# A change to a kernel

A Trainium2 kernel in Tile. Each change is traced through the code before it is run; then its result is given, and at the end why.

## The inputs

From the reference program:

~~~python
kernel_name = 'mk_cond_seq_d2_seqx_r4_11c476'
~~~

The reference program's inputs, by name, type and shape:

~~~text
x: float32 [64, 64, 256]
cond_1024: float32 [64, 256]
mask_BxSxSx11_ik0: int32 [64, 64, 64, 11]
L0_cond_W_self: float32 [256, 512]
L0_cond_b_self: float32 [256]
L0_cond_w_bias: float32 [11]
L0_cond_b_bias: float32 []
L0_cond_Wq: float32 [2, 256, 256]
L0_cond_bq: float32 [2, 256]
L0_cond_Wk: float32 [2, 256, 256]
L0_cond_bk: float32 [2, 256]
L0_cond_Wout: float32 [2, 16, 16, 256]
L0_cond_bout: float32 [2, 256]
L1_cond_Wqkv: float32 [256, 768]
L1_cond_bqkv: float32 [768]
L1_cond_Wproj: float32 [256, 256]
L1_cond_bproj: float32 [256]
L1_cond_W1: float32 [256, 1024]
L1_cond_b1: float32 [1024]
L1_cond_W2: float32 [1024, 256]
L1_cond_b2: float32 [256]
L1_cond_Wt: float32 [256, 1536]
L1_cond_bt: float32 [1536]
L1_cond_g1: float32 [256]
L1_cond_be1: float32 [256]
L1_cond_g2: float32 [256]
L1_cond_be2: float32 [256]
~~~

## The kernel

This version passes the check below.

~~~python
from contextlib import ExitStack
import concourse.bass as bass
import concourse.tile as tile
from concourse import mybir
from concourse.bass import ds, ts
from concourse.masks import make_identity
from concourse._compat import with_exitstack
F32 = mybir.dt.float32
I32 = mybir.dt.int32
AF = mybir.ActivationFunctionType
ALU = mybir.AluOpType
AX = mybir.AxisListType
PSUM = bass.MemoryType.PSUM
DRAM = bass.MemoryType.DRAM
P = 128
B, N, D = 64, 64, 256
H, HD = 16, 16
M = 20
L = 11
MLP = 1024
GB = 8
GT = GB * N
NG = B // GB
NT = GT // P
NEG = -9000000000000000.0
EPS = 1e-5
SCALE = 0.25
_COLS = [
    ("b_self", 2), ("bq0", 2), ("bq1", 2), ("bk0", 2), ("bk1", 2),
    ("bq", 2), ("bk", 2), ("bv", 2), ("bproj", 2), ("b1", 8), ("b2", 2), ("bt", 12),
    ("g1", 2), ("be1", 2), ("g2", 2), ("be2", 2),
]
COL = {}
NCOL = 0
for _n, _c in _COLS:
    COL[_n] = NCOL
    NCOL += _c
@with_exitstack
def graph_attention_then_dit_block(
    ctx: ExitStack,
    tc: tile.TileContext,
    x: bass.AP,
    x_t: bass.AP,
    cond: bass.AP,
    adj: bass.AP,
    adj_t: bass.AP,
    vecs: bass.AP,
    w_self: bass.AP,
    w_bias: bass.AP,
    b_bias: bass.AP,
    wq: bass.AP,
    wk: bass.AP,
    wout: bass.AP,
    bout: bass.AP,
    wqkv: bass.AP,
    wproj: bass.AP,
    w1: bass.AP,
    w2: bass.AP,
    wt: bass.AP,
    out: bass.AP,
):
    nc = tc.nc
    ctx.enter_context(tc.manual_schedule())
    const = ctx.enter_context(tc.tile_pool(name="const", bufs=1))
    wpool = ctx.enter_context(tc.tile_pool(name="weights", bufs=1))
    gp = ctx.enter_context(tc.tile_pool(name="group", bufs=1))
    two = ctx.enter_context(tc.tile_pool(name="two", bufs=2))
    small = ctx.enter_context(tc.tile_pool(name="small", bufs=2))
    dram = ctx.enter_context(tc.tile_pool(name="scratch", bufs=2, space=DRAM))
    ps = ctx.enter_context(tc.tile_pool(name="ps", bufs=1, space=PSUM))
    def unit(name):
        return gp.tile([P, 512], F32, tag="u", name=name, bufs=8)
    turn = [0]
    ring = [4]
    def bank(name):
        turn[0] = (turn[0] + 1) % ring[0]
        return ps.tile([P, 512], F32, tag=f"s{turn[0]}", name=name)
    def pair(which, name):
        return ps.tile([P, 2, 512], F32, tag=which, name=name)
    class Group:
        pass
    groups = [Group() for _ in range(NG)]
    def load_x(g):
        G = groups[g]
        G.x = two.tile([P, NT, D], F32, tag="x_g", name="x_g")
        nc.sync.dma_start(G.x, x[ts(g, GT), :].rearrange("(j p) f -> p j f", p=P))
    def load_xT(g):
        G = groups[g]
        G.xT = gp.tile([P, 2, GT], F32, tag="xT", name="xT")
        nc.sync.dma_start(G.xT, x_t[:, ts(g, GT)].rearrange("(c p) t -> p c t", p=P))
    def load_adj(g):
        G = groups[g]
        G.adj = []
        for src in (adj[ts(g, GT), 0 : M * L], adj_t[ts(g, GT), :]):
            a_d = two.tile([P, NT, M * L], I32, tag="a_d", name="a_d")
            nc.sync.dma_start(a_d, src.rearrange("(j p) c -> p j c", p=P))
            G.adj.append(a_d)
    def load_w(name, src, k, n, eng):
        t = wpool.tile([P, k, n], F32, tag=name, name=name)
        eng.dma_start(t, src.rearrange("(k p) n -> p k n", p=P))
        return t
    load_x(0)
    w_self_sb = load_w("w_self", w_self[0:D], 2, D, nc.scalar)
    vec = const.tile([P, NCOL], F32, name="vec")
    nc.scalar.dma_start(vec, vecs)
    cond_sb = unit("cond_sb")
    nc.sync.dma_start(cond_sb[0:B, 0:D], cond)
    w_self_q = unit("w_self_q").rearrange("p (k n) -> p k n", k=2)
    nc.sync.dma_start(w_self_q, w_self[D : 2 * D].rearrange("(k p) n -> p k n", p=P))
    load_xT(0)
    load_adj(0)
    wb = const.tile([P, L], F32, name="wb")
    nc.gpsimd.dma_start(wb, w_bias.partition_broadcast(P))
    bb = const.tile([P, 1], F32, name="bb")
    nc.gpsimd.dma_start(bb, b_bias.partition_broadcast(P))
    bout_sb = const.tile([4 * M, 2 * D], F32, name="bout_sb")
    nc.gpsimd.dma_start(bout_sb, bout.partition_broadcast(4 * M))
    wk_sb = [load_w(f"wk{d}", wk[d], 2, D, nc.scalar) for d in range(2)]
    wq_sb = [load_w(f"wq{d}", wq[d], 2, D, nc.scalar) for d in range(2)]
    wout_sb = load_w("wout", wout, 2, 2 * D, nc.scalar)
    def col(name, c):
        return vec[:, COL[name] + c : COL[name] + c + 1]
    ident = const.tile([P, P], F32, name="ident")
    make_identity(nc, ident)
    hmask = const.tile([P, 8], F32, name="hmask")
    nc.gpsimd.memset(hmask, SCALE)
    nc.gpsimd.affine_select(
        out=hmask, in_=hmask, pattern=[[-HD, 8]], compare_op=ALU.is_ge, fill=0.0, base=0, channel_multiplier=1
    )
    nc.gpsimd.affine_select(
        out=hmask, in_=hmask, pattern=[[HD, 8]], compare_op=ALU.is_ge, fill=0.0, base=HD - 1, channel_multiplier=-1
    )
    hmask4 = const.tile([P, 4], F32, name="hmask4")
    nc.gpsimd.tensor_tensor(hmask4, hmask[:, 0:4], hmask[:, 4:8], ALU.add)
    mhalf = const.tile([P, 2], F32, name="mhalf")
    nc.gpsimd.memset(mhalf, -0.5)
    vblk = const.tile([6 * M, GB, 3, 6 * HD], F32, name="vblk")
    nc.gpsimd.memset(vblk, 0.0)
    v1 = [const.tile([P, 2, 2, 8, 2, HD], F32, name=f"v1_{i}") for i in range(2)]
    for t in v1:
        nc.gpsimd.memset(t, 0.0)
    siluT = const.tile([P, 2, B], F32, name="siluT")
    qwT = const.tile([P, 2, B], F32, name="qwT")
    gate = const.tile([P, 4, B], F32, name="gate")
    amp1 = const.tile([P, 2, B], F32, name="amp1")
    off1 = const.tile([P, 2, B], F32, name="off1")
    amp2 = const.tile([P, 2, B], F32, name="amp2")
    off2 = const.tile([P, 2, B], F32, name="off2")
    def conditioning_of_self():
        pc = bank("pc")
        for c in range(2):
            nc.tensor.transpose(pc[:, ts(c, B)], cond_sb[0:B, ts(c, P)], ident[0:B, 0:B])
        condT = unit("condT")[:, 0 : 2 * B].rearrange("p (c b) -> p c b", c=2)
        nc.vector.tensor_copy(condT, pc[:, 0 : 2 * B].rearrange("p (c b) -> p c b", c=2))
        nc.scalar.activation(siluT, condT, AF.Silu)
        pq = bank("pqw")
        for c in range(2):
            for k in range(2):
                nc.tensor.matmul(
                    pq[:, ts(c, B)], w_self_q[:, k, ts(c, P)], condT[:, k, :], start=(k == 0), stop=(k == 1)
                )
        nc.vector.tensor_copy(qwT, pq[:, 0 : 2 * B].rearrange("p (c b) -> p c b", c=2))
    tp_of = {}
    def time_projection(t):
        wt_sb = unit("wt_sb").rearrange("p (k n) -> p k n", k=2)
        nc.sync.dma_start(wt_sb, wt[:, ts(t, 2 * P)].rearrange("(k p) n -> p k n", p=P))
        pt = bank("pt")
        for c in range(2):
            for k in range(2):
                nc.tensor.matmul(pt[:, ts(c, B)], wt_sb[:, k, ts(c, P)], siluT[:, k, :], start=(k == 0), stop=(k == 1))
        if t % 3 == 2:
            dst = gate[:, ts(t // 3, 2), :]
        else:
            dst = unit("tp")[:, 0 : 2 * B].rearrange("p (c b) -> p c b", c=2)
        c0 = COL["bt"] + 2 * t
        nc.vector.tensor_tensor(
            dst, pt[:, 0 : 2 * B].rearrange("p (c b) -> p c b", c=2),
            vec[:, c0 : c0 + 2].unsqueeze(2).to_broadcast([P, 2, B]), ALU.add,
        )
        tp_of[t] = dst
        if t % 3 == 1:
            amp, off, g_, be_ = ((amp1, off1, "g1", "be1"), (amp2, off2, "g2", "be2"))[t // 3]
            shift, scale = tp_of[t - 1], tp_of[t]
            for c in range(2):
                nc.vector.tensor_scalar(amp[:, c, :], scale[:, c, :], 1.0, col(g_, c), ALU.add, ALU.mult)
                nc.vector.tensor_scalar(off[:, c, :], scale[:, c, :], 1.0, col(be_, c), ALU.add, ALU.mult)
                nc.vector.tensor_tensor(off[:, c, :], off[:, c, :], shift[:, c, :], ALU.add)
    def nonzero_rows(g):
        G = groups[g]
        rs = small.tile([P, NT], F32, tag="rs", name="rs", bufs=1)
        nc.vector.tensor_reduce(rs, G.x, AX.X, ALU.add)
        nz = small.tile([P, NT], F32, tag="nz", name="nz", bufs=1)
        nc.vector.tensor_scalar(nz, rs, 0.0, None, ALU.not_equal)
        nzd = dram.tile([GT], F32, tag="nzd", name="nzd")
        nc.sync.dma_start(nzd.rearrange("(j p) -> p j", p=P), nz)
        G.nzb = gp.tile([P, GT], F32, tag="nzb", name="nzb")
        nc.sync.dma_start(G.nzb, nzd.partition_broadcast(P))
    def self_features(g, c):
        G = groups[g]
        if c == 0:
            G.sfT = two.tile([P, 2, GT], F32, tag="sfT", name="sfT")
            G.kv = gp.tile([P, 2, GB * M], F32, tag="kv", name="kv")
        tq = gp.tile([P, GT], F32, tag="tq", name="tq")
        nc.gpsimd.tensor_tensor(
            tq.rearrange("p (b n) -> p b n", n=N), G.nzb.rearrange("p (b n) -> p b n", n=N),
            qwT[:, c, ts(g, GB)].unsqueeze(2).to_broadcast([P, GB, N]), ALU.mult,
        )
        pf = bank("pf")
        for k in range(2):
            nc.tensor.matmul(pf, w_self_sb[:, k, ts(c, P)], G.xT[:, k, :], start=(k == 0), stop=(k == 1))
        nc.vector.scalar_tensor_tensor(G.sfT[:, c, :], pf, col("b_self", c), tq, ALU.add, ALU.add)
        nc.gpsimd.tensor_copy(
            G.kv[:, c, :].rearrange("p (b m) -> p b m", m=M),
            G.sfT[:, c, :].rearrange("p (b n) -> p b n", n=N)[:, :, 0:M],
        )
    def mask_step(g, i):
        G = groups[g]
        rows = NT * M
        d, what = divmod(i, 3)
        if i == 0:
            G.cnt = small.tile([P, 2 * rows], F32, tag="cnt", name="cnt", bufs=1)
            G.vb = small.tile([P, 2 * rows], F32, tag="vb", name="vb", bufs=1)
        a3 = G.adj[d].rearrange("p j (m l) -> p (j m) l", l=L) if d < 2 else None
        if d < 2 and what == 0:
            nc.vector.tensor_reduce(G.cnt[:, ts(d, rows)], a3, AX.X, ALU.add)
        elif d < 2 and what == 1:
            nc.vector.tensor_tensor(a3.bitcast(F32), a3, wb.unsqueeze(1).to_broadcast([P, rows, L]), ALU.mult)
        elif d < 2:
            nc.vector.tensor_reduce(G.vb[:, ts(d, rows)], a3.bitcast(F32), AX.X, ALU.add)
        else:
            G.keep = small.tile([P, 2, NT, M], F32, tag="keep", name="keep")
            keep_f = G.keep.rearrange("p d j m -> p (d j m)")
            nc.vector.tensor_scalar(keep_f, G.cnt, 0.0, None, ALU.is_gt)
            G.term = small.tile([P, 2, NT, M], F32, tag="term", name="term")
            term_f = G.term.rearrange("p d j m -> p (d j m)")
            nc.vector.tensor_scalar(term_f, keep_f, -1.0, -NEG, ALU.add, ALU.mult)
            nc.vector.scalar_tensor_tensor(term_f, G.vb, bb, term_f, ALU.add, ALU.add)
    def graph_v(g, h2):
        G = groups[g]
        if h2 == 0:
            G.vd = dram.tile([GB * M, 2 * D], F32, tag="vd", name="vd")
        pv = bank("pv")
        for k in range(2):
            nc.tensor.matmul(
                pv[0 : 4 * M, :], G.kv[:, k, ts(h2, 4 * M)], wout_sb[:, k, :], start=(k == 0), stop=(k == 1)
            )
        v_sb = small.tile([4 * M, 2 * D], F32, tag="v_sb", name="v_sb", bufs=1)
        nc.vector.tensor_tensor(v_sb, pv[0 : 4 * M, :], bout_sb, ALU.add)
        nc.sync.dma_start(G.vd[ts(h2, 4 * M), :], v_sb)
    def graph_v_spread(g):
        src = groups[g].vd.rearrange("(b m) (d f) -> d m b f", m=M, d=2)
        for r in range(3):
            n = (6 if r == 0 else 5) * HD
            first = 0 if r == 0 else (6 + 5 * (r - 1)) * HD
            for d in range(2):
                nc.sync.dma_start(vblk[ds((2 * r + d) * M, M), :, r, 0:n], src[d][:, :, ds(first, n)])
    def graph_k(g, d):
        G = groups[g]
        if d == 0:
            G.kT = gp.tile([P, NT, 2, 2, 2 * M], F32, tag="kT", name="kT")
        pk = bank("pk")
        for c in range(2):
            for k in range(2):
                nc.tensor.matmul(
                    pk[:, ts(c, GB * M)], wk_sb[d][:, k, ts(c, P)], G.kv[:, k, :], start=(k == 0), stop=(k == 1)
                )
        for c in range(2):
            nc.scalar.activation(
                G.kT[:, :, d, c, :], pk[:, ts(c, GB * M)].rearrange("p (j r) -> p j r", j=NT), AF.Identity,
                bias=col(f"bk{d}", c),
            )
    def graph_q(g, d, c):
        G = groups[g]
        if d == 0 and c == 0:
            G.qT = gp.tile([P, 2, 2, GT], F32, tag="qT", name="qT")
        pq = bank("pqT")
        for k in range(2):
            nc.tensor.matmul(pq, wq_sb[d][:, k, ts(c, P)], G.sfT[:, k, :], start=(k == 0), stop=(k == 1))
        nc.scalar.activation(G.qT[:, d, c, :], pq, AF.Identity, bias=col(f"bq{d}", c))
    class Tile:
        pass
    def graph_keys(g, j):
        G = groups[g]
        G.kblk = getattr(G, "kblk", {})
        kblk = G.kblk[j] = two.tile([P, 2, 2, 2, 4 * M], F32, tag="kblk", name="kblk")
        nc.gpsimd.tensor_tensor(
            kblk.rearrange("p d c s (h m) -> p (d c s) h m", h=4),
            G.kT[:, j].rearrange("p d c (s m) -> p (d c s) m", s=2).unsqueeze(2).to_broadcast([P, 8, 4, M]),
            hmask4.unsqueeze(1).unsqueeze(3).to_broadcast([P, 8, 4, M]), ALU.mult,
        )
    def graph_scores(g, j, which):
        G = groups[g]
        t = Tile()
        t.g, t.j = g, j
        t.pa = pair(which, "pa")
        kblk = G.kblk[j]
        for d in range(2):
            for c in range(2):
                for r in range(2):
                    for s in range(2):
                        nc.tensor.matmul(
                            t.pa[ts(s, N), r, ds((2 * d + c) * 4 * M, 4 * M)],
                            G.qT[ts(r, 64), d, c, ds(j * P + s * N, N)],
                            kblk[ts(r, 64), d, c, s, :], start=True, stop=True,
                        )
        return t
    def graph_masked(t):
        G, j = groups[t.g], t.j
        t.w = two.tile([P, H, 2, M], F32, tag="w", name="w")
        for d in range(2):
            nc.vector.tensor_tensor(
                t.w[:, :, d, :].rearrange("p (r h) m -> p r h m", r=2),
                t.pa[:, :, ts(d, 8 * M)].rearrange("p r (h m) -> p r h m", h=8),
                G.keep[:, d, j, :].unsqueeze(1).unsqueeze(1).to_broadcast([P, 2, 8, M]), ALU.mult,
            )
        nc.gpsimd.tensor_tensor(t.w, t.w, G.term[:, :, j, :].unsqueeze(1).to_broadcast([P, H, 2, M]), ALU.add)
    def graph_exp(t):
        wf = t.w.rearrange("p h d m -> p (h d) m")
        mx = small.tile([P, 2 * H], F32, tag="mx", name="mx")
        nc.vector.tensor_reduce(mx, wf, AX.X, ALU.max)
        nc.vector.tensor_tensor(wf, wf, mx.unsqueeze(2).to_broadcast([P, 2 * H, M]), ALU.subtract)
        nc.scalar.activation(wf, wf, AF.Exp)
    def graph_normal(t):
        wf = t.w.rearrange("p h d m -> p (h d) m")
        sm = small.tile([P, 2 * H], F32, tag="sm", name="sm")
        nc.vector.tensor_reduce(sm, wf, AX.X, ALU.add)
        nc.vector.reciprocal(sm, sm)
        nc.gpsimd.tensor_tensor(wf, wf, sm.unsqueeze(2).to_broadcast([P, 2 * H, M]), ALU.mult)
    def graph_turned(t):
        wT = t.wT = gp.tile([6 * M, 6, P], F32, tag="wT", name="wT")
        pa, pb = bank("pwa"), bank("pwb")
        for i in range(6):
            nh = 3 if i < 5 else 1
            nc.tensor.transpose(
                (pa if i < 4 else pb)[0 : 2 * nh * M, ts(i % 4, P)],
                t.w[:, ds(3 * i, nh)].rearrange("p h d m -> p (h d m)"), ident,
            )
        nc.scalar.copy(wT[:, 0:4, :], pa[0 : 6 * M, :].rearrange("p (i t) -> p i t", i=4))
        nc.scalar.copy(wT[:, 4, :], pb[0 : 6 * M, 0:P])
        nc.scalar.copy(wT[0 : 2 * M, 5, :], pb[0 : 2 * M, ts(1, P)])
    def graph_output(t, po):
        G, j, wT = groups[t.g], t.j, t.wT
        for c in range(2):
            nc.tensor.matmul(
                po[:, ts(c, P)], G.sfT[:, c, ts(j, P)], ident, start=(c == 0), stop=False, skip_group_check=True
            )
        for i in range(6):
            nh = 3 if i < 5 else 1
            for s in range(2):
                nc.tensor.matmul(
                    po[ts(s, N), ds(i * 3 * HD, nh * HD)], wT[0 : 2 * nh * M, i, ts(s, N)],
                    vblk[0 : 2 * nh * M, 2 * j + s, 0:nh, ts(i, HD)],
                    start=False, stop=(i == 5), skip_group_check=True,
                )
        if j == 0:
            G.x1 = two.tile([P, NT, D], F32, tag="x1", name="x1")
        nc.vector.scalar_tensor_tensor(G.x1[:, j, :], po[:, 0:D], 0.0, G.x[:, j, :], ALU.max, ALU.add)
    def norm_stats(key, xs, j):
        if j % 2 == 0:
            key.mv = getattr(key, "mv", {})
            key.mv[j // 2] = small.tile([P, 2, 2], F32, tag="mv", name="mv", bufs=3)
        st = small.tile([P, 6], F32, tag="st", name="st")
        nc.vector.bn_stats(st, xs[:, j, :])
        nc.vector.bn_aggr(key.mv[j // 2][:, j % 2, :], st)
    def norm_rstd(key, j2):
        key.rstd = small.tile([P, 2], F32, tag="rstd", name="rstd")
        nc.vector.tensor_scalar(key.rstd, key.mv[j2][:, :, 1], EPS, None, ALU.add)
        nc.gpsimd.tensor_tensor(key.rstd, key.rstd, mhalf, ALU.pow)
    def normed(key, xs, j2):
        key.xn = two.tile([P, 2, D], F32, tag="xn", name="xn")
        for i in range(2):
            nc.vector.tensor_scalar(
                key.xn[:, i, :], xs[:, 2 * j2 + i, :], key.mv[j2][:, i, 0:1], key.rstd[:, i : i + 1],
                ALU.subtract, ALU.mult,
            )
    def modulated(key, hT, j2, amp, off, g):
        pt = bank("phT")
        for c in range(2):
            for i in range(2):
                nc.tensor.transpose(pt[:, ds((2 * c + i) * P, P)], key.xn[:, i, ts(c, P)], ident)
        h4 = hT[:, :, ts(j2, 2 * P)].rearrange("p c (b n) -> p c b n", n=N)
        b4 = ds(g * GB + 4 * j2, 4)
        nc.vector.tensor_tensor(
            h4, pt.rearrange("p (c b n) -> p c b n", c=2, n=N),
            amp[:, :, b4].unsqueeze(3).to_broadcast([P, 2, 4, N]), ALU.mult,
        )
        nc.gpsimd.tensor_tensor(h4, h4, off[:, :, b4].unsqueeze(3).to_broadcast([P, 2, 4, N]), ALU.add)
    def new_hT(name):
        return gp.tile([P, 2, GT], F32, tag=name, name=name)
    def block_qk(g, i, c):
        G = groups[g]
        if i == 1 and c == 0:
            G.qk = gp.tile([P, 2, 2, GT], F32, tag="qk", name="qk")
        pp = bank("pqk")
        for k in range(2):
            nc.tensor.matmul(pp, wqkv_sb[:, k, ds(i * D + c * P, P)], G.hT[:, k, :], start=(k == 0), stop=(k == 1))
        nc.scalar.activation(G.qk[:, i, c, :], pp, AF.Identity, bias=col("bk" if i else "bq", c))
    def block_v(g, j2):
        pv = bank("pv1")
        for t in range(2):
            for k in range(2):
                nc.tensor.matmul(
                    pv[:, ts(t, D)], groups[g].hT[:, k, ts(2 * j2 + t, P)], wqkv_sb[:, k, 2 * D : 3 * D],
                    start=(k == 0), stop=(k == 1),
                )
        pv5 = pv.rearrange("p (t i r e) -> p t i r e", t=2, i=8, r=2)
        for r in range(2):
            nc.scalar.copy(v1[j2][ts(r, N), :, 0, :, r, :], pv5[0:N, :, :, r, :])
            nc.vector.tensor_copy(v1[j2][ts(r, N), :, 1, :, r, :], pv5[N:P, :, :, r, :])
    def block_keys(g, j):
        G = groups[g]
        G.kb = getattr(G, "kb", {})
        kb = G.kb[j] = two.tile([P, 2, 2, 4 * N], F32, tag="kb", name="kb")
        for c in range(2):
            nc.gpsimd.tensor_tensor(
                kb[:, c].rearrange("p s (h m) -> p s h m", h=4),
                G.qk[:, 1, c, ts(j, P)].rearrange("p (s m) -> p s m", s=2).unsqueeze(2).to_broadcast([P, 2, 4, N]),
                hmask4.unsqueeze(1).unsqueeze(3).to_broadcast([P, 2, 4, N]), ALU.mult,
            )
    def block_scores(g, j):
        G = groups[g]
        t = Tile()
        t.g, t.j = g, j
        t.pa = pair("pe", "psc")
        for c in range(2):
            for r in range(2):
                for s in range(2):
                    nc.tensor.matmul(
                        t.pa[ts(s, N), r, ts(c, 4 * N)], G.qk[ts(r, 64), 0, c, ds(j * P + s * N, N)],
                        G.kb[j][ts(r, 64), c, s, :], start=True, stop=True,
                    )
        return t
    def block_exp(t):
        pa3 = t.pa.rearrange("p r (h m) -> p (r h) m", m=N)
        mx = small.tile([P, H], F32, tag="mx1", name="mx1")
        nc.vector.tensor_reduce(mx, pa3, AX.X, ALU.max)
        t.pr = two.tile([P, H, N], F32, tag="pr", name="pr")
        nc.vector.tensor_tensor(t.pr, pa3, mx.unsqueeze(2).to_broadcast([P, H, N]), ALU.subtract)
        nc.scalar.activation(t.pr, t.pr, AF.Exp)
    def block_normal(t):
        sm = small.tile([P, H], F32, tag="sm1", name="sm1")
        nc.vector.tensor_reduce(sm, t.pr, AX.X, ALU.add)
        nc.vector.reciprocal(sm, sm)
        nc.gpsimd.tensor_tensor(t.pr, t.pr, sm.unsqueeze(2).to_broadcast([P, H, N]), ALU.mult)
    def block_turned(t):
        t.pT = gp.tile([P, 8, P], F32, tag="pT", name="pT")
        for q4 in range(2):
            pt = bank("ppT")
            for i in range(4):
                nc.tensor.transpose(
                    pt[:, ts(i, P)], t.pr[:, ts(q4 * 4 + i, 2), :].rearrange("p h m -> p (h m)"), ident
                )
            nc.scalar.copy(t.pT[:, ts(q4, 4), :], pt.rearrange("p (i t) -> p i t", i=4))
    def block_attended(t, pa):
        G, j = groups[t.g], t.j
        for c in range(2):
            for s in range(2):
                for i in range(4):
                    nc.tensor.matmul(
                        pa[ts(i, 32), ds(c * P + s * N, N)],
                        v1[j // 2][:, j % 2, s, 4 * c + i].rearrange("p r e -> p (r e)"),
                        t.pT[:, 4 * c + i, ts(s, N)], start=True, stop=True,
                        tile_position=(0, 32 * i),
                    )
        if j == 0:
            G.aoT = gp.tile([P, 2, GT], F32, tag="aoT", name="aoT")
        nc.vector.tensor_tensor(
            G.aoT[:, :, ts(j, P)], pa[:, 0 : 2 * P].rearrange("p (c t) -> p c t", c=2),
            vec[:, COL["bv"] : COL["bv"] + 2].unsqueeze(2).to_broadcast([P, 2, P]), ALU.add,
        )
    def gated(dst, py, bname, which, g, c):
        nc.vector.scalar_tensor_tensor(
            dst.rearrange("p (b n) -> p b n", n=N), py.rearrange("p (b n) -> p b n", n=N),
            col(bname, c), gate[:, 2 * which + c, ts(g, GB)].unsqueeze(2).to_broadcast([P, GB, N]),
            ALU.add, ALU.mult,
        )
    def block_proj(g, c):
        G = groups[g]
        py = bank("pproj")
        for k in range(2):
            nc.tensor.matmul(py, wproj_sb[:, k, ts(c, P)], G.aoT[:, k, :], start=(k == 0), stop=(k == 1))
        if c == 0:
            G.yT = []
        G.yT.append(unit("yT"))
        gated(G.yT[c], py, "bproj", 0, g, c)
    def residual(yT, dst, res, j2):
        pt = bank("pyT")
        for jj in range(2):
            for c in range(2):
                nc.tensor.transpose(pt[:, ds(jj * D + c * P, P)], yT[c][:, ts(2 * j2 + jj, P)], ident)
        nc.vector.tensor_tensor(
            dst[:, ts(j2, 2), :], pt.rearrange("p (j f) -> p j f", j=2), res[:, ts(j2, 2), :], ALU.add
        )
    def mlp_up(g, m, ps_of):
        G = groups[g]
        if m == 0:
            G.u = []
        pu = ps_of()
        for k in range(2):
            nc.tensor.matmul(pu, w1_sb[:, k, ts(m, P)], G.h2T[:, k, :], start=(k == 0), stop=(k == 1))
        G.u.append(unit("u"))
        nc.scalar.activation(G.u[m], pu, AF.Gelu, bias=col("b1", m))
    def mlp_down(g, c, ms):
        G = groups[g]
        for m in ms:
            if m == 0:
                G.py = ps.tile([P, 512], F32, tag="s3", name="py")
            nc.tensor.matmul(G.py, w2_sb[:, m, ts(c, P)], G.u[m], start=(m == 0), stop=(m == 7))
        if ms[-1] == 7:
            if c == 0:
                y = gp.tile([P, 2, GT], F32, tag="h2T", name="y2T")
                G.y2T = [y[:, i, :] for i in range(2)]
            gated(G.y2T[c], G.py, "b2", 1, g, c)
    def mlp_out(g, j2):
        G = groups[g]
        residual(G.y2T, G.x2, G.x2, j2)
        if j2 == 1:
            nc.sync.dma_start(out[ts(g, GT), :].rearrange("(j p) f -> p j f", p=P), G.x2)
    def none():
        pass
    def slot(g, j, before, fill, beside):
        ring[0] = 3
        turn[0] %= 3
        e_on, c_on = 0 <= g < NG, g + 1 < NG
        E = block_scores(g, j) if e_on else None
        C = graph_scores(g + 1, j, "pc") if c_on else None
        Eb, Cb = before
        fill(0)
        if j + 1 < NT:
            if e_on:
                block_keys(g, j + 1)
            if c_on:
                graph_keys(g + 1, j + 1)
        if E:
            block_exp(E)
        if C:
            graph_masked(C)
        if Eb:
            block_turned(Eb)
        fill(1)
        if Cb:
            graph_turned(Cb)
        if E:
            block_normal(E)
        beside(0)
        fill(2)
        if C:
            graph_exp(C)
        if Eb or Cb:
            pp = pair("pe", "pao")
        if Eb:
            block_attended(Eb, pp[:, 0])
        fill(3)
        if Cb:
            graph_output(Cb, pp[:, 1])
            norm_stats(groups[g + 1], groups[g + 1].x1, j - 1)
        if C:
            graph_normal(C)
        beside(1)
        fill(4)
        return E, C
    def boundary(g, before, first=False):
        Eb, Cb = before
        ring[0] = 4
        e_on, c_on, a_on, m_on = 0 <= g < NG, g + 1 < NG, g + 2 < NG, g - 2 >= 0
        G = groups[g] if e_on else None
        if c_on:
            graph_v(g + 1, 0)
            graph_v(g + 1, 1)
        if m_on:
            mlp_out(g - 2, 0)
            mlp_out(g - 2, 1)
        if c_on:
            graph_k(g + 1, 0)
            graph_k(g + 1, 1)
            graph_keys(g + 1, 0)
        if Eb:
            block_turned(Eb)
        if Cb:
            graph_turned(Cb)
        if c_on:
            graph_q(g + 1, 0, 0)
        if Eb or Cb:
            pp = pair("pe", "pao")
        if Eb:
            block_attended(Eb, pp[:, 0])
        if Cb:
            graph_output(Cb, pp[:, 1])
            norm_stats(G, G.x1, 3)
            norm_rstd(G, 1)
        if c_on:
            graph_v_spread(g + 1)
            graph_q(g + 1, 0, 1)
        if a_on:
            load_x(g + 2)
            load_adj(g + 2)
            load_xT(g + 2)
        if Eb:
            block_proj(g - 1, 0)
        if Cb:
            normed(G, G.x1, 1)
        if Eb:
            block_proj(g - 1, 1)
        if Cb:
            modulated(G, G.hT, 1, amp1, off1, g)
        if c_on:
            graph_q(g + 1, 1, 0)
        K = [Tile(), Tile()]
        if Eb:
            A = groups[g - 1]
            A.x2 = two.tile([P, NT, D], F32, tag="x2", name="x2")
            for j2 in range(2):
                residual(A.yT, A.x2, A.x1, j2)
                for i in range(2):
                    norm_stats(K[j2], A.x2, 2 * j2 + i)
                norm_rstd(K[j2], j2)
        if e_on:
            block_qk(g, 1, 0)
            block_qk(g, 1, 1)
            block_keys(g, 0)
        if Eb:
            for j2 in range(2):
                normed(K[j2], A.x2, j2)
        if e_on:
            block_qk(g, 0, 0)
        if Eb:
            A.h2T = new_hT("h2T")
            modulated(K[0], A.h2T, 0, amp2, off2, g - 1)
        if e_on:
            block_qk(g, 0, 1)
        if Eb:
            modulated(K[1], A.h2T, 1, amp2, off2, g - 1)
        if c_on:
            graph_q(g + 1, 1, 1)
    def period(g):
        m_on, a_on, e_on = g - 1 >= 0, g + 2 < NG, 0 <= g < NG
        banks = {}
        def up(m):
            if m_on:
                mlp_up(g - 1, m, lambda: bank("pu"))
        def up_pair(m, r):
            if m_on:
                if r == 0:
                    banks["p"] = pair("pc", "pu2")
                mlp_up(g - 1, m, lambda: banks["p"][:, r])
        def down(c, *ms):
            if m_on:
                mlp_down(g - 1, c, ms)
        def a_self(c):
            if a_on:
                self_features(g + 2, c)
        def vals(j2):
            if e_on:
                block_v(g, j2)
        def masks(*steps):
            if a_on:
                for i in steps:
                    mask_step(g + 2, i)
        def ln1_half():
            if g + 1 < NG:
                K = groups[g + 1]
                norm_rstd(K, 0)
                normed(K, K.x1, 0)
                K.hT = new_hT("hT")
                modulated(K, K.hT, 0, amp1, off1, g + 1)
        fills = [
            [lambda: up(0), lambda: vals(0), lambda: vals(1), lambda: up_pair(1, 0), lambda: up_pair(2, 1)],
            [lambda: up(3), lambda: down(0, 0, 1), lambda: down(0, 2), lambda: up_pair(4, 0), lambda: up_pair(5, 1)],
            [lambda: up(6), lambda: down(0, 3, 4), lambda: a_self(0), lambda: up_pair(7, 0), lambda: down(0, 5, 6, 7)],
            [lambda: down(1, 0, 1), lambda: down(1, 2, 3), lambda: a_self(1), lambda: down(1, 4, 5), lambda: (ln1_half(), down(1, 6, 7))],
        ]
        besides = [
            [lambda: nonzero_rows(g + 2) if a_on else None, lambda: masks(0)],
            [lambda: masks(1), lambda: masks(2)],
            [lambda: masks(3), lambda: masks(4)],
            [lambda: masks(5, 6), none],
        ]
        before = None, None
        for j in range(NT):
            before = slot(g, j, before, lambda i: fills[j][i](), lambda i: besides[j][i]())
        return before
    conditioning_of_self()
    nonzero_rows(0)
    self_features(0, 0)
    self_features(0, 1)
    wqkv_sb = load_w("wqkv", wqkv, 2, 3 * D, nc.scalar)
    wproj_sb = load_w("wproj", wproj, 2, D, nc.scalar)
    w1_sb = load_w("w1", w1, 2, MLP, nc.scalar)
    w2_sb = load_w("w2", w2, 8, D, nc.scalar)
    for i in range(7):
        mask_step(0, i)
    load_x(1)
    load_adj(1)
    before = None, None
    boundary(-1, before)
    load_xT(1)
    for t in range(6):
        time_projection(t)
    before = period(-1)
    for g in range(NG):
        boundary(g, before)
        before = period(g)
    boundary(NG, before)
    last = NG - 1
    ring[0] = 3
    for m in range(9):
        if m < 8:
            mlp_up(last, m, lambda: bank("pu"))
        if m > 0:
            mlp_down(last, 0, (m - 1,))
    mlp_down(last, 1, tuple(range(8)))
    ring[0] = 4
    mlp_out(last, 0)
    mlp_out(last, 1)
def kernel(**inputs):
    import numpy as np
    import concourse.bacc as bacc
    from concourse.bass_utils import run_bass_kernel_spmd
    a = {k: np.asarray(v) for k, v in inputs.items()}
    l0 = {k[len("L0_cond_"):]: v for k, v in a.items() if k.startswith("L0_cond_")}
    l1 = {k[len("L1_cond_"):]: v for k, v in a.items() if k.startswith("L1_cond_")}
    adj = a["mask_BxSxSx11_ik0"]
    order = np.arange(D).reshape(2, 2, 4, HD).transpose(1, 0, 2, 3).reshape(-1)
    in_order = np.concatenate([order, D + order, 2 * D + np.arange(D)])
    l1["bqkv"], l1["Wqkv"] = l1["bqkv"][in_order], l1["Wqkv"][:, in_order]
    for name in ("Wq", "bq", "Wk", "bk"):
        l0[name] = l0[name][:, order]
    v_order = np.concatenate([np.arange(r, H, 3) for r in range(3)])
    for name in ("Wout", "bout"):
        v = l0[name]
        l0[name] = v.reshape((2, H, HD) + v.shape[3 if name == "Wout" else 2 :])[:, v_order]
    vectors = [
        l0["b_self"], l0["bq"][0], l0["bq"][1], l0["bk"][0], l0["bk"][1],
        l1["bqkv"], l1["bproj"], l1["b1"], l1["b2"], l1["bt"],
        l1["g1"], l1["be1"], l1["g2"], l1["be2"],
    ]
    arrays = {
        "x": a["x"].reshape(B * N, D),
        "x_t": a["x"].reshape(B * N, D).T,
        "cond": a["cond_1024"],
        "adj": adj.reshape(B * N, N * L),
        "adj_t": adj[:, :M].transpose(0, 2, 1, 3).reshape(B * N, M * L),
        "vecs": np.concatenate([v.reshape(-1, P) for v in vectors]).T,
        "w_self": l0["W_self"].T,
        "w_bias": l0["w_bias"],
        "b_bias": l0["b_bias"].reshape(1),
        "wq": l0["Wq"].transpose(0, 2, 1),
        "wk": l0["Wk"].transpose(0, 2, 1),
        "wout": l0["Wout"].transpose(3, 0, 1, 2).reshape(D, 2 * D),
        "bout": l0["bout"].reshape(2 * D),
        "wqkv": l1["Wqkv"],
        "wproj": l1["Wproj"],
        "w1": l1["W1"],
        "w2": l1["W2"],
        "wt": l1["Wt"],
    }
    nc = bacc.Bacc("TRN2", target_bir_lowering=False, num_devices=1)
    sent, args = {}, []
    for name, v in arrays.items():
        v = np.ascontiguousarray(v)
        sent[f"in_{name}"] = v
        args.append(nc.dram_tensor(f"in_{name}", v.shape, mybir.dt.from_np(v.dtype), kind="ExternalInput").ap())
    args.append(nc.dram_tensor("out_0", (B * N, D), F32, kind="ExternalOutput").ap())
    with tile.TileContext(nc) as tc:
        graph_attention_then_dit_block(tc, *args)
    r = run_bass_kernel_spmd(nc, [sent], core_ids=[0])
    return r.results[0]["out_0"].reshape(B, N, D)
~~~

## The check

Each version is built for the chip and then run in the instruction-level simulator with its race detector on. The run must end, and the outputs must be finite and agree with the reference within bounds. A version can fail by a data race, a semaphore race, a deadlock, NaN or inf, wrong values, a read of memory that it has not written, or a refusal by the build. The simulator fills memory that was never written with NaN and refuses most reads of bytes that still belong to an earlier tile. Tile gives a tile its slot at its first write; tiles of one tag take their slots in the order in which the code first writes them, while other ready work may be reordered; a deadlock over slots is found when the kernel is built.

## Change 1, to the kernel above

~~~diff
--- before.py
+++ after.py
@@ -99,15 +99,15 @@
         t = wpool.tile([P, k, n], F32, tag=name, name=name)
         eng.dma_start(t, src.rearrange("(k p) n -> p k n", p=P))
         return t
-    load_x(0)
     w_self_sb = load_w("w_self", w_self[0:D], 2, D, nc.scalar)
+    load_xT(0)
     vec = const.tile([P, NCOL], F32, name="vec")
     nc.scalar.dma_start(vec, vecs)
     cond_sb = unit("cond_sb")
     nc.sync.dma_start(cond_sb[0:B, 0:D], cond)
+    load_x(0)
     w_self_q = unit("w_self_q").rearrange("p (k n) -> p k n", k=2)
-    nc.sync.dma_start(w_self_q, w_self[D : 2 * D].rearrange("(k p) n -> p k n", p=P))
-    load_xT(0)
+    nc.scalar.dma_start(w_self_q, w_self[D : 2 * D].rearrange("(k p) n -> p k n", p=P))
     load_adj(0)
     wb = const.tile([P, L], F32, name="wb")
     nc.gpsimd.dma_start(wb, w_bias.partition_broadcast(P))
@@ -116,8 +116,8 @@
     bout_sb = const.tile([4 * M, 2 * D], F32, name="bout_sb")
     nc.gpsimd.dma_start(bout_sb, bout.partition_broadcast(4 * M))
     wk_sb = [load_w(f"wk{d}", wk[d], 2, D, nc.scalar) for d in range(2)]
+    wout_sb = load_w("wout", wout, 2, 2 * D, nc.scalar)
     wq_sb = [load_w(f"wq{d}", wq[d], 2, D, nc.scalar) for d in range(2)]
-    wout_sb = load_w("wout", wout, 2, 2 * D, nc.scalar)
     def col(name, c):
         return vec[:, COL[name] + c : COL[name] + c + 1]
     ident = const.tile([P, P], F32, name="ident")
@@ -189,11 +189,19 @@
         G = groups[g]
         rs = small.tile([P, NT], F32, tag="rs", name="rs", bufs=1)
         nc.vector.tensor_reduce(rs, G.x, AX.X, ALU.add)
+        G.nzb = gp.tile([P, GT], F32, tag="nzb", name="nzb")
+        if g == 0:
+            nzw = unit("nzw").rearrange("p (j n) -> p j n", j=NT)
+            nc.vector.tensor_scalar(nzw, rs.unsqueeze(2).to_broadcast([P, NT, P]), 0.0, None, ALU.not_equal)
+            pz = bank("pz")
+            for j in range(NT):
+                nc.tensor.matmul(pz[:, ts(j, P)], nzw[:, j, :], ident, start=True, stop=True)
+            nc.scalar.copy(G.nzb, pz)
+            return
         nz = small.tile([P, NT], F32, tag="nz", name="nz", bufs=1)
         nc.vector.tensor_scalar(nz, rs, 0.0, None, ALU.not_equal)
         nzd = dram.tile([GT], F32, tag="nzd", name="nzd")
         nc.sync.dma_start(nzd.rearrange("(j p) -> p j", p=P), nz)
-        G.nzb = gp.tile([P, GT], F32, tag="nzb", name="nzb")
         nc.sync.dma_start(G.nzb, nzd.partition_broadcast(P))
     def self_features(g, c):
         G = groups[g]
@@ -244,7 +252,7 @@
             nc.tensor.matmul(
                 pv[0 : 4 * M, :], G.kv[:, k, ts(h2, 4 * M)], wout_sb[:, k, :], start=(k == 0), stop=(k == 1)
             )
-        v_sb = small.tile([4 * M, 2 * D], F32, tag="v_sb", name="v_sb", bufs=1)
+        v_sb = small.tile([4 * M, 2 * D], F32, tag="v_sb", name="v_sb")
         nc.vector.tensor_tensor(v_sb, pv[0 : 4 * M, :], bout_sb, ALU.add)
         nc.sync.dma_start(G.vd[ts(h2, 4 * M), :], v_sb)
     def graph_v_spread(g):
@@ -405,8 +413,8 @@
                 )
         pv5 = pv.rearrange("p (t i r e) -> p t i r e", t=2, i=8, r=2)
         for r in range(2):
-            nc.scalar.copy(v1[j2][ts(r, N), :, 0, :, r, :], pv5[0:N, :, :, r, :])
-            nc.vector.tensor_copy(v1[j2][ts(r, N), :, 1, :, r, :], pv5[N:P, :, :, r, :])
+            for s in range(2):
+                nc.scalar.copy(v1[j2][ts(r, N), s, :, :, r, :], pv5[ts(s, N), :, :, r, :])
     def block_keys(g, j):
         G = groups[g]
         G.kb = getattr(G, "kb", {})
@@ -458,7 +466,7 @@
                 for i in range(4):
                     nc.tensor.matmul(
                         pa[ts(i, 32), ds(c * P + s * N, N)],
-                        v1[j // 2][:, j % 2, s, 4 * c + i].rearrange("p r e -> p (r e)"),
+                        v1[j // 2][:, s, j % 2, 4 * c + i].rearrange("p r e -> p (r e)"),
                         t.pT[:, 4 * c + i, ts(s, N)], start=True, stop=True,
                         tile_position=(0, 32 * i),
                     )
@@ -491,41 +499,40 @@
         nc.vector.tensor_tensor(
             dst[:, ts(j2, 2), :], pt.rearrange("p (j f) -> p j f", j=2), res[:, ts(j2, 2), :], ALU.add
         )
-    def mlp_up(g, m, ps_of):
+    def mlp_up(g, m):
         G = groups[g]
         if m == 0:
             G.u = []
-        pu = ps_of()
+        pu = bank("pu")
         for k in range(2):
             nc.tensor.matmul(pu, w1_sb[:, k, ts(m, P)], G.h2T[:, k, :], start=(k == 0), stop=(k == 1))
         G.u.append(unit("u"))
         nc.scalar.activation(G.u[m], pu, AF.Gelu, bias=col("b1", m))
-    def mlp_down(g, c, ms):
+    def mlp_down(g, c, *ms):
         G = groups[g]
         for m in ms:
             if m == 0:
                 G.py = ps.tile([P, 512], F32, tag="s3", name="py")
             nc.tensor.matmul(G.py, w2_sb[:, m, ts(c, P)], G.u[m], start=(m == 0), stop=(m == 7))
-        if ms[-1] == 7:
-            if c == 0:
-                y = gp.tile([P, 2, GT], F32, tag="h2T", name="y2T")
-                G.y2T = [y[:, i, :] for i in range(2)]
-            gated(G.y2T[c], G.py, "b2", 1, g, c)
+    def mlp_gated(g, c):
+        G = groups[g]
+        if c == 0:
+            y = gp.tile([P, 2, GT], F32, tag="h2T", name="y2T")
+            G.y2T = [y[:, i, :] for i in range(2)]
+        gated(G.y2T[c], G.py, "b2", 1, g, c)
     def mlp_out(g, j2):
         G = groups[g]
         residual(G.y2T, G.x2, G.x2, j2)
         if j2 == 1:
             nc.sync.dma_start(out[ts(g, GT), :].rearrange("(j p) f -> p j f", p=P), G.x2)
-    def none():
-        pass
-    def slot(g, j, before, fill, beside):
+    def slot(g, j, before, fill):
         ring[0] = 3
         turn[0] %= 3
         e_on, c_on = 0 <= g < NG, g + 1 < NG
+        Eb, Cb = before
         E = block_scores(g, j) if e_on else None
         C = graph_scores(g + 1, j, "pc") if c_on else None
-        Eb, Cb = before
-        fill(0)
+        fill("f0")
         if j + 1 < NT:
             if e_on:
                 block_keys(g, j + 1)
@@ -537,55 +544,54 @@
             graph_masked(C)
         if Eb:
             block_turned(Eb)
-        fill(1)
         if Cb:
             graph_turned(Cb)
+        fill("d0")
         if E:
             block_normal(E)
-        beside(0)
-        fill(2)
+        fill("f1")
         if C:
             graph_exp(C)
-        if Eb or Cb:
-            pp = pair("pe", "pao")
-        if Eb:
-            block_attended(Eb, pp[:, 0])
-        fill(3)
+        if Eb:
+            block_attended(Eb, pair("pe", "pao")[:, 0])
         if Cb:
-            graph_output(Cb, pp[:, 1])
+            graph_output(Cb, pair("pc", "po")[:, 0])
             norm_stats(groups[g + 1], groups[g + 1].x1, j - 1)
+        fill("f2")
         if C:
             graph_normal(C)
-        beside(1)
-        fill(4)
+        fill("d1")
+        fill("f3")
         return E, C
-    def boundary(g, before, first=False):
+    def boundary(g, before):
         Eb, Cb = before
-        ring[0] = 4
+        ring[0] = 4 if g < NG else 3
+        turn[0] %= 3
         e_on, c_on, a_on, m_on = 0 <= g < NG, g + 1 < NG, g + 2 < NG, g - 2 >= 0
         G = groups[g] if e_on else None
         if c_on:
-            graph_v(g + 1, 0)
+            graph_k(g + 1, 0)
+            graph_k(g + 1, 1)
+        if m_on and g < NG:
+            mlp_gated(g - 2, 1)
+        if c_on:
             graph_v(g + 1, 1)
-        if m_on:
+            graph_keys(g + 1, 0)
+        if m_on and g < NG:
             mlp_out(g - 2, 0)
             mlp_out(g - 2, 1)
-        if c_on:
-            graph_k(g + 1, 0)
-            graph_k(g + 1, 1)
-            graph_keys(g + 1, 0)
         if Eb:
             block_turned(Eb)
         if Cb:
             graph_turned(Cb)
+        if g == NG:
+            mlp_down(g - 2, 1, *range(4))
         if c_on:
             graph_q(g + 1, 0, 0)
-        if Eb or Cb:
-            pp = pair("pe", "pao")
-        if Eb:
-            block_attended(Eb, pp[:, 0])
+        if Eb:
+            block_attended(Eb, pair("pe", "pao")[:, 0])
         if Cb:
-            graph_output(Cb, pp[:, 1])
+            graph_output(Cb, pair("pc", "po")[:, 0])
             norm_stats(G, G.x1, 3)
             norm_rstd(G, 1)
         if c_on:
@@ -593,8 +599,8 @@
             graph_q(g + 1, 0, 1)
         if a_on:
             load_x(g + 2)
+            load_xT(g + 2)
             load_adj(g + 2)
-            load_xT(g + 2)
         if Eb:
             block_proj(g - 1, 0)
         if Cb:
@@ -614,6 +620,8 @@
                 for i in range(2):
                     norm_stats(K[j2], A.x2, 2 * j2 + i)
                 norm_rstd(K[j2], j2)
+        if g == NG:
+            mlp_down(g - 2, 1, 4, 5)
         if e_on:
             block_qk(g, 1, 0)
             block_qk(g, 1, 1)
@@ -624,91 +632,152 @@
         if e_on:
             block_qk(g, 0, 0)
         if Eb:
-            A.h2T = new_hT("h2T")
+            A.h2T = new_hT("h2T") if g < NG else gp.tile([P, 2, GT], F32, tag="hT", name="h2T")
             modulated(K[0], A.h2T, 0, amp2, off2, g - 1)
+        if g == NG:
+            mlp_down(g - 2, 1, 6, 7)
         if e_on:
             block_qk(g, 0, 1)
         if Eb:
             modulated(K[1], A.h2T, 1, amp2, off2, g - 1)
         if c_on:
             graph_q(g + 1, 1, 1)
+        if a_on and g >= 0:
+            nonzero_rows(g + 2)
+    def half_normed(g, step):
+        G = groups[g]
+        if step == 0:
+            norm_rstd(G, 0)
+        elif step == 1:
+            normed(G, G.x1, 0)
+        else:
+            G.hT = new_hT("hT")
+            modulated(G, G.hT, 0, amp1, off1, g)
     def period(g):
-        m_on, a_on, e_on = g - 1 >= 0, g + 2 < NG, 0 <= g < NG
-        banks = {}
-        def up(m):
-            if m_on:
-                mlp_up(g - 1, m, lambda: bank("pu"))
-        def up_pair(m, r):
-            if m_on:
-                if r == 0:
-                    banks["p"] = pair("pc", "pu2")
-                mlp_up(g - 1, m, lambda: banks["p"][:, r])
+        m, n, a = g - 1, g + 1, g + 2
+        def up(*ms):
+            return [(mlp_up, m, i) for i in ms] if m >= 0 else []
         def down(c, *ms):
-            if m_on:
-                mlp_down(g - 1, c, ms)
-        def a_self(c):
-            if a_on:
-                self_features(g + 2, c)
-        def vals(j2):
-            if e_on:
-                block_v(g, j2)
+            return [(mlp_down, m, c) + ms] if m >= 0 and (g < NG - 1 or c == 0) else []
         def masks(*steps):
-            if a_on:
-                for i in steps:
-                    mask_step(g + 2, i)
-        def ln1_half():
-            if g + 1 < NG:
-                K = groups[g + 1]
-                norm_rstd(K, 0)
-                normed(K, K.x1, 0)
-                K.hT = new_hT("hT")
-                modulated(K, K.hT, 0, amp1, off1, g + 1)
+            return [(mask_step, a, i) for i in steps] if a < NG else []
+        def ahead(f, *args):
+            return [(f, a) + args] if a < NG else []
+        def next_(f, *args):
+            return [(f, n) + args] if n < NG else []
         fills = [
-            [lambda: up(0), lambda: vals(0), lambda: vals(1), lambda: up_pair(1, 0), lambda: up_pair(2, 1)],
-            [lambda: up(3), lambda: down(0, 0, 1), lambda: down(0, 2), lambda: up_pair(4, 0), lambda: up_pair(5, 1)],
-            [lambda: up(6), lambda: down(0, 3, 4), lambda: a_self(0), lambda: up_pair(7, 0), lambda: down(0, 5, 6, 7)],
-            [lambda: down(1, 0, 1), lambda: down(1, 2, 3), lambda: a_self(1), lambda: down(1, 4, 5), lambda: (ln1_half(), down(1, 6, 7))],
-        ]
-        besides = [
-            [lambda: nonzero_rows(g + 2) if a_on else None, lambda: masks(0)],
-            [lambda: masks(1), lambda: masks(2)],
-            [lambda: masks(3), lambda: masks(4)],
-            [lambda: masks(5, 6), none],
+            {
+                "d0": masks(0),
+                "f1": [(block_v, g, 0)],
+                "f2": [(block_v, g, 1)],
+                "d1": masks(1),
+                "f3": up(0, 1, 2, 3),
+            },
+            {
+                "f0": down(0, 0, 1),
+                "d0": masks(2),
+                "f1": ahead(self_features, 0),
+                "f2": ahead(self_features, 1),
+                "d1": masks(3),
+                "f3": up(4, 5),
+            },
+            {
+                "f0": down(0, 2, 3),
+                "d0": masks(4),
+                "f1": down(0, 4, 5),
+                "f2": ahead(graph_v, 0),
+                "d1": masks(5) + next_(half_normed, 0),
+                "f3": up(6, 7),
+            },
+            {
+                "f0": down(0, 6, 7),
+                "d0": masks(6) + next_(half_normed, 1) + ([(mlp_gated, m, 0)] if m >= 0 else []),
+                "f1": down(1, 0, 1, 2),
+                "f2": next_(half_normed, 2),
+                "f3": down(1, 3, 4, 5, 6, 7),
+            },
         ]
         before = None, None
         for j in range(NT):
-            before = slot(g, j, before, lambda i: fills[j][i](), lambda i: besides[j][i]())
+            def fill(where):
+                for f, *args in fills[j].get(where, []):
+                    f(*args)
+            before = slot(g, j, before, fill)
         return before
+    def first_period():
+        graph_keys(0, 1)
+        c = [graph_scores(0, 0, "pc"), graph_scores(0, 1, "pe")]
+        for i in range(2):
+            graph_masked(c[i])
+        time_projection(0)
+        time_projection(1)
+        graph_keys(0, 2)
+        for i in range(2):
+            graph_exp(c[i])
+        nonzero_rows(1)
+        for i in range(2):
+            graph_normal(c[i])
+        graph_keys(0, 3)
+        time_projection(2)
+        c += [graph_scores(0, 2, "pc"), graph_scores(0, 3, "pe")]
+        for i in range(2):
+            graph_turned(c[i])
+            graph_masked(c[2 + i])
+            if i == 0:
+                self_features(1, 0)
+            graph_output(c[i], bank("po"))
+            norm_stats(groups[0], groups[0].x1, i)
+            graph_exp(c[2 + i])
+            mask_step(1, i)
+        half_normed(0, 0)
+        self_features(1, 1)
+        for i in range(2):
+            graph_normal(c[2 + i])
+            mask_step(1, 2 + i)
+        half_normed(0, 1)
+        graph_v(1, 0)
+        half_normed(0, 2)
+        graph_turned(c[2])
+        time_projection(3)
+        graph_output(c[2], bank("po"))
+        norm_stats(groups[0], groups[0].x1, 2)
+        time_projection(4)
+        time_projection(5)
+        for i in range(4, 7):
+            mask_step(1, i)
+        return None, c[3]
     conditioning_of_self()
     nonzero_rows(0)
     self_features(0, 0)
     self_features(0, 1)
+    for i in range(7):
+        mask_step(0, i)
+    graph_v(0, 0)
+    boundary(-1, (None, None))
     wqkv_sb = load_w("wqkv", wqkv, 2, 3 * D, nc.scalar)
     wproj_sb = load_w("wproj", wproj, 2, D, nc.scalar)
     w1_sb = load_w("w1", w1, 2, MLP, nc.scalar)
     w2_sb = load_w("w2", w2, 8, D, nc.scalar)
-    for i in range(7):
-        mask_step(0, i)
-    load_x(1)
-    load_adj(1)
-    before = None, None
-    boundary(-1, before)
-    load_xT(1)
-    for t in range(6):
-        time_projection(t)
-    before = period(-1)
+    before = first_period()
     for g in range(NG):
         boundary(g, before)
         before = period(g)
     boundary(NG, before)
     last = NG - 1
+    mlp_gated(last - 1, 1)
     ring[0] = 3
-    for m in range(9):
-        if m < 8:
-            mlp_up(last, m, lambda: bank("pu"))
-        if m > 0:
-            mlp_down(last, 0, (m - 1,))
-    mlp_down(last, 1, tuple(range(8)))
+    turn[0] = 0
+    for i in range(9):
+        if i < 8:
+            mlp_up(last, i)
+        if i == 1:
+            mlp_out(last - 1, 0)
+            mlp_out(last - 1, 1)
+        if i > 0:
+            mlp_down(last, 0, i - 1)
+    mlp_gated(last, 0)
+    mlp_down(last, 1, *range(8))
+    mlp_gated(last, 1)
     ring[0] = 4
     mlp_out(last, 0)
     mlp_out(last, 1)
~~~

### Trace

1. Hunks in order.
- Load order: `load_xT(0)`, `load_x(0)` moved; `w_self_q` goes to the scalar queue; `wout` precedes `wq`.
- `nonzero_rows`: for g == 0 a unit `nzw`, a bank `pz`, four matmuls and a scalar copy into `nzb`.
- `v_sb`: bufs 1 to 2.
- `block_v` and `block_attended`: v1's two middle axes swap meaning; all four copies on ScalarE.
- `mlp_up`, `mlp_down`: new signatures; `mlp_gated` split off.
- `slot`: fills by name; `graph_output` moves to tag pc.
- `boundary`: graph_k first, `mlp_gated(g - 2, 1)` inside, `graph_v(g+1, 1)` only, special cases for g == NG, `nonzero_rows(g + 2)` at the end.
- `period`, `half_normed`, `first_period`, start and tail rewritten.

2. `nonzero_rows(0)`. `nzw` is [128, 4, 128], the flag of token (p, j) repeated over n. A matmul computes lhsT.T @ rhs, so `pz[m, j*128+n]` = sum over p of nzw[p,j,m]*ident[p,n] = flag of token j*128+n, equal in every row m. That is the token order of `(j p)` in the old path. Four `start=True` matmuls share a bank: the Trainium skill's PSUM page says first_mm clears bits over the bank, not data, and none accumulates. ScalarE may read PSUM. `ident` is written by `make_identity` earlier. Units in use: cond_sb, w_self_q, condT, nzw, four of eight.

3. v1 layout. The write is `v1[j2][ts(r, N), s, :, :, r, :]` with shape [64, 2, 8, 16]; the source `pv5[ts(s, N), :, :, r, :]` is [64, t, i, e], the same. The read is `v1[j // 2][:, s, j % 2, 4 * c + i]`, so axis 1 is s and axis 2 is t. They agree. The zero half (other r on other partitions) comes from the memset and is not overwritten, because r selects both the partitions and the r axis.

4. Are both halves of `vd` and every `kv` written first? `graph_v(0, 0)` precedes `boundary(-1)`, which does `graph_v(0, 1)` and then the spread. `graph_v(1, 0)` is in `first_period`, and `boundary(0)` does half 1. `period(0)` slot 2 does `graph_v(2, 0)` after `self_features(2, 0)` and `(2, 1)` in slot 1. For g = 6 and 7 `ahead` is empty, and `boundary(7)` has c_on false. `kv` has one slot; kv(2) in `period(0)` comes after graph_k(1) and graph_v(1, 1) in `boundary(0)`.

5. Loads for g+2. `boundary(0)`: `load_x(2)` takes x(0)'s slot after `graph_output` of c[3] read it. `load_xT(2)` follows self_features(1). `load_adj(2)` follows mask steps 0..6 of group 1, all in `first_period`. `nonzero_rows(2)` comes last, after `load_x(2)`. In `boundary(-1)` it is skipped and `first_period` calls `nonzero_rows(1)` before `self_features(1, 0)`. Mask steps in a period: 0,1 / 2,3 / 4,5 / 6; keep and term exist before the next period.

6. `first_period` rings. kblk: keys 0 and 1, scores 0 and 1, then keys 2 and 3; two slots suffice. w: c[2]'s w is first written after `graph_turned(c[0])`, c[3]'s after `graph_turned(c[1])`. wT: turned then output each time, one slot. pc and pe for c[2], c[3] come after `graph_masked` of c[0], c[1]. Modulation of group 0 needs amp1 and off1; `time_projection(1)` is earlier. mv[0] is complete after norm_stats 0 and 1, before `half_normed(0, 0)`; mv[1] is begun with j = 2 and finished in `boundary(0)`. vblk(0) is overwritten by `graph_v_spread(1)` only after c[3]'s output.

7. Bank s3. `py` of c = 1 stays live across the period's end until `mlp_gated(g - 2, 1)`, but `boundary` sets ring 4 and issues two graph_k banks before it. Counting turn: start 0; conditioning 2, nzb 3, self_features 0 and 1, graph_v 2. `boundary(-1)` uses 7 banks: turn 1. `first_period` uses 19: turn 0. `boundary(0)` uses 14: turn 2. `period(0)` uses 18 with ring 3: turn 2. `boundary(1)` uses 22: turn 0. `period(1)` uses 26: turn 2. So in `boundary(2)` the first pk is s3 while py(0) is unread.

8. Is that a cycle? PE waits at pk for the release of py, which needs gated on VectorE. gated reads `G.py`, whose last matmul `down(1, 3, 4, 5, 6, 7)` is ahead of pk on PE. VectorE work before gated (slot 3's pieces) depends on PE work also ahead of pk. graph_k's own reader is ScalarE and comes after. Nothing closes a loop: gated is ready work on another engine, and py was first written before pk, so the tag's order holds. Even a refusal to pass the blocked matmul would not stop here, because gated is on VectorE and does not depend on pk. This costs waiting time.

9. pc and pe. In `slot`, C's scores hold pc until `graph_masked`, then `pair("pc", "po")` takes it and the x1 write reads it before the next slot's scores. pe: scores, block_exp, attended. Banks: s0..s3, pc 2, pe 2 = 8. `graph_output` into `[:, 0]` starts with `start=True` once and its later columns find bits clear, in a bank of its own; `bank("po")` is also [P, 512].

10. Units and h2T. In `boundary(8)`, u(6) fills all eight units because `period(7)` omits `down(1)`. `mlp_down(6, 1, 0..3)` is issued before `block_proj(7, 0)` writes yT, so four units become free; 4,5 and 6,7 follow. ring is 3 there, so no bank touches py. h2T(7) takes tag hT, whose hT(7) was last read by block_v in `period(7)`. y2T(6) keeps tag h2T until `mlp_out(6)` in the tail, before `mlp_gated(7, 0)` writes the next. x2(6) and x2(7) use both slots. In middle periods, `mlp_gated(m, 0)` in slot 3 follows `up(6, 7)` of slot 2, so h2T is readable until done.

11. `half_normed(n, 0)` in slot 2 "d1" follows norm_stats j = 1 of that slot; step 1 in slot 3 precedes step 2. hT(n) replaces hT(g) after block_qk and block_v of slot 0. `fill` uses j of the same trip. `wqkv_sb` is bound before any block_qk, since `boundary(-1)` has e_on false.

12. Space in bytes per partition: const about 24360, weights 38912, group 64256, two 70528, small about 8900 with the second v_sb; total about 206956 against about 208 KiB. It fits.

13. Weighing: no wrong operand, unwritten read or misplaced index was found. The riskiest new access is pk's write to s3 while py is live; the release by `mlp_gated(g - 2, 1)` on VectorE, independent of pk, closes it. The remaining doubt is a slot deadlock at build. A pass is the forecast.

Verdict before the run: it passes the check (chance of passing: 82 in 100).

### Result

The version passed the check. It also gave the right result on a Trainium2 chip.

## Why change 1 passed

A near version deadlocked:

~~~text
DeadlockException: Deadlock detected!
Tile yT_6104 (needed by I-6105, InstTensorScalarPtr from kernel.py::480) is waiting for a slot of tag 'u' of pool 'group' (bufs=8); all of that tag's slots are held by u_5868, u_5873, u_5878, u_5883, u_5944, u_5949, u_6010, u_6015.
If the tiles on a line above must be live at the same time, raise bufs= for their tag or give some of them another tag.
  line 831, in kernel: with tile.TileContext(nc) as tc:
~~~

From that version to this one:

~~~diff
--- before.py
+++ after.py
@@ -585,4 +585,6 @@
         if Cb:
             graph_turned(Cb)
+        if g == NG:
+            mlp_down(g - 2, 1, *range(4))
         if c_on:
             graph_q(g + 1, 0, 0)
@@ -620,5 +622,5 @@
                 norm_rstd(K[j2], j2)
         if g == NG:
-            mlp_down(g - 2, 1, *range(4))
+            mlp_down(g - 2, 1, 4, 5)
         if e_on:
             block_qk(g, 1, 0)
@@ -634,5 +636,5 @@
             modulated(K[0], A.h2T, 0, amp2, off2, g - 1)
         if g == NG:
-            mlp_down(g - 2, 1, *range(4, 8))
+            mlp_down(g - 2, 1, 6, 7)
         if e_on:
             block_qk(g, 0, 1)
~~~

The tightest place is the tag `u` in `boundary(NG, before)`. With NG = 8, `period(7)` issues `up` for all eight m of group 6, but `down` returns nothing for c = 1 when g is NG - 1. All eight slots of `u` therefore enter `boundary(8)` still awaiting their c = 1 matmuls. `block_proj(7, 0)` and `block_proj(7, 1)` then each need a slot for `unit("yT")`, which `gated` first writes.

The line that keeps it right is `mlp_down(g - 2, 1, *range(4))`, placed after the `block_turned`/`graph_turned` calls and ahead of both `block_proj` calls. It is the last reader of four units, so four slots come free and two are needed.

The near version had that same call only after the loop with `residual(A.yT, A.x2, A.x1, j2)`. Its message says that yT_6104 waits while eight `u_` tiles hold every slot. Their ids fall in groups of four, two and two, like `up(0, 1, 2, 3)`, `up(4, 5)` and `up(6, 7)`. The loop is likely this: yT waits for a unit, and the releasing matmuls stand behind transposes that read yT. The message names the tag and its holders; the order comes from the code. A deadlocked build gives no program for the chip.

The trace in hindsight. Step 10 decided it: it says that `period(7)` omits `down(1)`, that u(6) fills all eight units, and that the first four c = 1 matmuls precede the yT write. The near message bears out the second part, eight `u_` tiles holding every slot; the others are read from the code, and the diff shows that the place of those matmuls matters.

The bank counts of step 7 (7, 19, 14, 18, 22, 26) and the sum of 206956 bytes in step 12 recount correctly. Step 13 named pk on s3 as the riskiest access, although the place that a neighbouring edit broke was the one in step 10.

Step 8 rested partly on how the allocator treats pk while py is live. The build settles that doubt and step 13's doubt of a slot deadlock for this version.

To carry over. When a change delays the last readers of a tag's tiles past a phase boundary, count the live tiles there and check that enough last reads do not stand behind the next first write of that tag or behind work that waits for it, above all in the final trip, where the schedule differs.
